# A change to a kernel

A Trainium2 kernel in Tile for eight cores. Each change is traced through the code before it is run; then its result is given, and at the end why.

## The reference

~~~python
import numpy as np
import jax
import jax.numpy as jnp
def _softmax(x, axis=-1):
    return jax.nn.softmax(x, axis=axis)
def _gelu(x):
    return jax.nn.gelu(x, approximate=True)
def _silu(x):
    return jax.nn.silu(x)
def _sigmoid(x):
    return jax.nn.sigmoid(x)
def _layernorm(x, axis=-1, eps=1e-05):
    m = jnp.mean(x, axis=axis, keepdims=True)
    v = jnp.var(x, axis=axis, keepdims=True)
    return (x - m) / jnp.sqrt(v + eps)
def _scatter_add(tgt, idx, src, axis=0):
    return tgt.at[idx].add(src)
def _segment_sum(src, seg, n):
    return jax.ops.segment_sum(src, seg, n)
kernel_name = 'mk_macaron_d1_jaxref_r8_ae3ad2'
def setup_float32(seed: int=0):
    np.random.seed(seed)
    _w = jnp.asarray
    def _L0_attn_setup():
        import jax, jax.numpy as jnp
        import numpy as np
        D_MODEL = 256
        N_HEAD = 16
        SEM_DIM = 128
        GEO_DIM = 128
        ATTN_DIM = 256
        ROPE_BASE = 10000.0
        def _rope(x, base=ROPE_BASE):
            S, d = (x.shape[-2], x.shape[-1])
            inv_freq = 1.0 / base ** (jnp.arange(0, d, 2, dtype=jnp.float32) / d)
            t = jnp.arange(S, dtype=jnp.float32)
            freqs = jnp.einsum('s,f->sf', t, inv_freq)
            cos, sin = (jnp.cos(freqs), jnp.sin(freqs))
            x1, x2 = (x[..., :d // 2], x[..., d // 2:])
            return jnp.concatenate([x1 * cos - x2 * sin, x1 * sin + x2 * cos], axis=-1).astype(x.dtype)
        def _split_heads(y, H):
            B, S, dim = y.shape
            return y.reshape(B, S, H, dim // H).transpose(0, 2, 1, 3)
        key = jax.random.key(0)
        ks = jax.random.split(key, 7)
        B, S = (2, 256)
        sd = 0.02
        return {'x': jax.random.normal(ks[0], (B, S, D_MODEL), dtype=jnp.float32), 'Wq_sem': jax.random.normal(ks[1], (SEM_DIM, D_MODEL), dtype=jnp.float32) * sd, 'Wk_sem': jax.random.normal(ks[2], (SEM_DIM, D_MODEL), dtype=jnp.float32) * sd, 'Wq_geo': jax.random.normal(ks[3], (GEO_DIM, D_MODEL), dtype=jnp.float32) * sd, 'Wk_geo': jax.random.normal(ks[4], (GEO_DIM, D_MODEL), dtype=jnp.float32) * sd, 'Wv': jax.random.normal(ks[5], (ATTN_DIM, D_MODEL), dtype=jnp.float32) * sd, 'Wo': jax.random.normal(ks[6], (D_MODEL, ATTN_DIM), dtype=jnp.float32) * sd}
    _L0_attn_in = _L0_attn_setup()
    def _L0_ffn_setup():
        import jax, jax.numpy as jnp
        import numpy as np
        L, N, E, H, K = (256, 8, 256, 1024, 8)
        key = jax.random.key(0)
        ks = jax.random.split(key, 6)
        return {'x': jax.random.normal(ks[0], (L, N, E), dtype=jnp.float32), 'proj1': jax.random.normal(ks[1], (H, E), dtype=jnp.float32) * 0.02, 'proj1_bias': jax.random.normal(ks[2], (H,), dtype=jnp.float32) * 0.02, 'proj2': jax.random.normal(ks[3], (E, H), dtype=jnp.float32) * 0.02, 'proj2_bias': jax.random.normal(ks[4], (E,), dtype=jnp.float32) * 0.02, 'gate_w': jax.random.normal(ks[5], (E, K), dtype=jnp.float32)}
    _L0_ffn_in = _L0_ffn_setup()
    _d = {'L0_attn_x': _L0_attn_in['x'], 'L0_attn_Wq_sem': _L0_attn_in['Wq_sem'], 'L0_attn_Wk_sem': _L0_attn_in['Wk_sem'], 'L0_attn_Wq_geo': _L0_attn_in['Wq_geo'], 'L0_attn_Wk_geo': _L0_attn_in['Wk_geo'], 'L0_attn_Wv': _L0_attn_in['Wv'], 'L0_attn_Wo': _L0_attn_in['Wo'], 'L0_ffn_proj1': _L0_ffn_in['proj1'], 'L0_ffn_proj1_bias': _L0_ffn_in['proj1_bias'], 'L0_ffn_proj2': _L0_ffn_in['proj2'], 'L0_ffn_proj2_bias': _L0_ffn_in['proj2_bias'], 'L0_ffn_gate_w': _L0_ffn_in['gate_w']}
    _x0 = _d['L0_attn_x']
    _d['L0_attn_x'] = jax.random.normal(jax.random.fold_in(jax.random.key(0), 1), (4, 1024, 256), dtype=_x0.dtype)
    del _x0
    return _d
def reference_float32(L0_attn_x, L0_attn_Wq_sem, L0_attn_Wk_sem, L0_attn_Wq_geo, L0_attn_Wk_geo, L0_attn_Wv, L0_attn_Wo, L0_ffn_proj1, L0_ffn_proj1_bias, L0_ffn_proj2, L0_ffn_proj2_bias, L0_ffn_gate_w):
    def _L0_attn_ref(x, Wq_sem, Wk_sem, Wq_geo, Wk_geo, Wv, Wo):
        import jax, jax.numpy as jnp
        import numpy as np
        D_MODEL = 256
        N_HEAD = 16
        SEM_DIM = 128
        GEO_DIM = 128
        ATTN_DIM = 256
        ROPE_BASE = 10000.0
        def _rope(x, base=ROPE_BASE):
            S, d = (x.shape[-2], x.shape[-1])
            inv_freq = 1.0 / base ** (jnp.arange(0, d, 2, dtype=jnp.float32) / d)
            t = jnp.arange(S, dtype=jnp.float32)
            freqs = jnp.einsum('s,f->sf', t, inv_freq)
            cos, sin = (jnp.cos(freqs), jnp.sin(freqs))
            x1, x2 = (x[..., :d // 2], x[..., d // 2:])
            return jnp.concatenate([x1 * cos - x2 * sin, x1 * sin + x2 * cos], axis=-1).astype(x.dtype)
        def _split_heads(y, H):
            B, S, dim = y.shape
            return y.reshape(B, S, H, dim // H).transpose(0, 2, 1, 3)
        B, S, _ = x.shape
        H = N_HEAD
        q_sem = _split_heads(x @ Wq_sem.T, H)
        k_sem = _split_heads(x @ Wk_sem.T, H)
        q_geo = _rope(_split_heads(x @ Wq_geo.T, H))
        k_geo = _rope(_split_heads(x @ Wk_geo.T, H))
        v = _split_heads(x @ Wv.T, H)
        q = jnp.concatenate([q_sem, q_geo], axis=-1)
        k = jnp.concatenate([k_sem, k_geo], axis=-1)
        scale = 1.0 / jnp.sqrt(jnp.asarray(q.shape[-1], dtype=jnp.float32))
        scores = jnp.einsum('bhqd,bhkd->bhqk', q, k).astype(jnp.float32) * scale
        causal = jnp.tril(jnp.ones((S, S), dtype=bool))
        scores = jnp.where(causal, scores, jnp.finfo(jnp.float32).min)
        attn = jax.nn.softmax(scores, axis=-1).astype(v.dtype)
        out = jnp.einsum('bhqk,bhkd->bhqd', attn, v)
        out = out.transpose(0, 2, 1, 3).reshape(B, S, ATTN_DIM)
        return out @ Wo.T
    def _L0_ffn_ref(x, proj1, proj1_bias, proj2, proj2_bias, gate_w):
        import jax, jax.numpy as jnp
        import numpy as np
        L, N, E, H, K = (256, 8, 256, 1024, 8)
        dst = jnp.argmax(jnp.einsum('lne,ek->lnk', x, gate_w), axis=-1)
        h = jax.nn.gelu(jnp.einsum('lne,he->lnh', x, proj1) + proj1_bias, approximate=False)
        out = jnp.einsum('lnh,eh->lne', h, proj2) + proj2_bias
        del dst
        return out
    x = L0_attn_x
    x = x + 0.5 * _L0_ffn_ref(_layernorm(x, axis=-1), L0_ffn_proj1, L0_ffn_proj1_bias, L0_ffn_proj2, L0_ffn_proj2_bias, L0_ffn_gate_w)
    x = x + _L0_attn_ref(_layernorm(x, axis=-1), L0_attn_Wq_sem, L0_attn_Wk_sem, L0_attn_Wq_geo, L0_attn_Wk_geo, L0_attn_Wv, L0_attn_Wo)
    x = x + 0.5 * _L0_ffn_ref(_layernorm(x, axis=-1), L0_ffn_proj1, L0_ffn_proj1_bias, L0_ffn_proj2, L0_ffn_proj2_bias, L0_ffn_gate_w)
    return x
_drawn_inputs = setup_float32
def setup_float32(seed=0):
    import zlib
    import numpy as np
    out = dict(_drawn_inputs(seed))
    spreads = {}
    factors = {'L0_attn_Wq_sem': 8.0,
     'L0_attn_Wk_sem': 8.0,
     'L0_attn_Wq_geo': 8.0,
     'L0_attn_Wk_geo': 8.0,
     'L0_attn_Wv': 6.493,
     'L0_attn_Wo': 6.297,
     'L0_ffn_proj1_bias': 7.984,
     'L0_ffn_proj2_bias': 2.934}
    for name, (base, spread) in spreads.items():
        noise = np.random.default_rng([zlib.crc32(name.encode()), seed]).standard_normal(out[name].shape)
        drawn = base * np.exp(spread * noise) if base else spread * noise
        out[name] = jnp.asarray(drawn.astype(out[name].dtype))
    for name, factor in factors.items():
        out[name] = (out[name] * factor).astype(out[name].dtype)
    return out
def setup_inputs():
    return {k: jnp.asarray(v).astype(jnp.bfloat16) for k, v in setup_float32(0).items()}
def reference(**inputs):
    out = reference_float32(**{k: v.astype(jnp.float32) for k, v in inputs.items()})
    return jax.tree.map(lambda v: v.astype(jnp.bfloat16), out)
~~~

## The kernel

This version passes the check below.

~~~python
import contextlib
import numpy as np
import ml_dtypes
from concourse import mybir, bass
from concourse.replica_groups import get_cc_xor_peer_info
BF = mybir.dt.bfloat16
F32 = mybir.dt.float32
ACTF = mybir.ActivationFunctionType
ALU = mybir.AluOpType
ET = mybir.EngineType
SHIFT = 32.0
def input_shard_spec():
    bat = ("core_a", "core_b")
    return {
        "L0_attn_x": (bat, "hbm", None),
        "L0_attn_Wq_sem": ("hbm", None),
        "L0_attn_Wk_sem": ("hbm", None),
        "L0_attn_Wq_geo": ("hbm", None),
        "L0_attn_Wk_geo": ("hbm", None),
        "L0_attn_Wv": ("hbm", None),
    }
def _constants():
    eye = np.eye(128, dtype=np.float32)
    pmq = np.zeros((2, 128, 128), np.float32)
    pmks = np.zeros((2, 128, 128), np.float32)
    pmkp = np.zeros((128, 128), np.float32)
    msum = np.zeros((2, 128, 128), np.float32)
    def rot(d):
        return (d + 4, -1.0) if d < 4 else (d - 4, 1.0)
    for h in range(8):
        g, j = divmod(h, 4)
        for d in range(8):
            sem, geo = h * 8 + d, 64 + h * 8 + d
            src, sign = rot(d)
            rsrc = 64 + h * 8 + src
            c = 32 * j
            pmq[g, sem, c + d] = 1.0
            pmq[g, geo, c + 8 + d] = 1.0
            pmq[g, rsrc, c + 16 + d] = sign
            pmks[g, sem, c + d] = 1.0
            pmkp[geo, h * 8 + d] = 1.0
            pmkp[rsrc, 64 + h * 8 + d] = sign
            for off in (8, 16):
                msum[g, h * 8 + d, c + off + d] = 1.0
                msum[g, 64 + h * 8 + d, c + off + d] = 1.0
    kk, qq = np.meshgrid(np.arange(128), np.arange(128), indexing="ij")
    mask = (qq >= kk).astype(np.float32)
    mats = [eye, pmq[0], pmq[1], pmkp, pmks[0], pmks[1], msum[0], msum[1], mask]
    cm = np.concatenate(mats, axis=1)
    inv = 1.0 / 10000.0 ** (np.arange(0, 8, 2, dtype=np.float64) / 8)
    th = np.arange(1024)[None, :] * inv[:, None]
    cos8 = np.concatenate([np.cos(th), np.cos(th)], 0)
    sin8 = np.concatenate([np.sin(th), np.sin(th)], 0)
    tq = np.zeros((128, 1024))
    for j in range(4):
        tq[32 * j : 32 * j + 8] = 1.0
        tq[32 * j + 8 : 32 * j + 16] = cos8
        tq[32 * j + 16 : 32 * j + 24] = sin8
    tk = np.concatenate([np.tile(cos8, (8, 1)), np.tile(sin8, (8, 1))], 0)
    b = ml_dtypes.bfloat16
    sel = np.kron(np.eye(8), np.ones((1, 128)))
    return cm.astype(b), np.concatenate([tq, tk], 1).astype(b), sel.astype(b)
def kernel(tc, ins, outs):
    nc = tc.nc
    out = outs[0]
    groups = [list(range(8))]
    cm_np, tab_np, sel_np = _constants()
    cm_d = nc.inline_tensor(cm_np, name="constmats")
    tab_d = nc.inline_tensor(tab_np, name="ropetabs")
    sel_d = nc.inline_tensor(sel_np, name="biassel")
    I = {k[3:]: v for k, v in ins.items()}
    pid = nc.partition_id()
    par = pid % 2
    with contextlib.ExitStack() as es:
        P1 = es.enter_context(tc.sbuf_pool(name="persist", bufs=1))
        WK = es.enter_context(tc.sbuf_pool(name="work", bufs=2))
        PP = es.enter_context(tc.sbuf_pool(name="pexp", bufs=5))
        PS = es.enter_context(tc.psum_pool(name="ps", bufs=2))
        def sb(shape, dt, name):
            return P1.tile(shape, dt, name=name)
        def pm(shape, dt, name):
            return PS.tile(shape, dt, name=name, tag="m")
        def po_(shape, dt, name):
            return PS.tile(shape, dt, name=name, tag="o")
        def psS(shape, dt, name):
            return PS.tile(shape, dt, name=name, tag="s")
        xT = [sb([128, 2, 2, 256], BF, f"xT{c}") for c in range(2)]
        x1own = sb([128, 4, 256], BF, "x1own")
        orcv = sb([128, 4, 128], BF, "orcv")
        every = sb([128, 8, 4, 256], BF, "every")
        x = sb([128, 4, 256], BF, "x")
        cm = sb([128, 9, 128], BF, "cm")
        tab = sb([128, 2, 2, 2, 256], BF, "tab")
        p1 = sb([128, 8, 256], BF, "p1")
        p2 = sb([128, 2, 1024], BF, "p2")
        b1r = sb([8, 128], BF, "b1r")
        b2 = sb([1, 256], BF, "b2")
        sel = sb([8, 1024], BF, "sel")
        aq = sb([128, 256], BF, "aq")
        ak = sb([128, 256], BF, "ak")
        av = sb([128, 256], BF, "av")
        wo = sb([128, 2, 2, 128], BF, "wo")
        cm_v = cm_d[:, :].rearrange("p (m c) -> p m c", c=128)
        x_v = I["attn_x"][0].rearrange("(t p) d -> p t d", p=128)
        p1_v = I["ffn_proj1"][:, :].rearrange("(t p) d -> p t d", p=128)
        nc.sync.dma_start(out=x[:, 0:2], in_=x_v[:, 0:2])
        nc.scalar.dma_start(out=cm[:, 0:1], in_=cm_v[:, 0:1])
        nc.scalar.dma_start(out=p1[:, 0:4], in_=p1_v[:, 0:4])
        nc.sync.dma_start(out=p1[:, 4:8], in_=p1_v[:, 4:8])
        nc.scalar.dma_start(out=x[:, 2:4], in_=x_v[:, 2:4])
        nc.sync.dma_start(out=b1r[:], in_=I["ffn_proj1_bias"][:].rearrange("(t p) -> t p", p=128))
        nc.sync.dma_start(out=p2[:], in_=I["ffn_proj2"][:, :].rearrange("(t p) d -> p t d", p=128))
        nc.sync.dma_start(out=cm[:, 1:], in_=cm_v[:, 1:])
        nc.sync.dma_start(out=aq[0:64], in_=I["attn_Wq_sem"][:, :])
        nc.sync.dma_start(out=aq[64:128], in_=I["attn_Wq_geo"][:, :])
        nc.sync.dma_start(out=ak[0:64], in_=I["attn_Wk_sem"][:, :])
        nc.sync.dma_start(out=ak[64:128], in_=I["attn_Wk_geo"][:, :])
        nc.sync.dma_start(out=av[:], in_=I["attn_Wv"][:, :])
        nc.sync.dma_start(out=b2[:], in_=I["ffn_proj2_bias"][:].rearrange("(o e) -> o e", o=1))
        nc.sync.dma_start(out=tab[:].rearrange("p m h c n -> p (m h c n)"), in_=tab_d[:, :])
        wo_v = I["attn_Wo"][:, :].rearrange("(t p) (g a) -> p t g a", p=128, a=128)
        nc.sync.dma_start(out=wo[:, :, 0], in_=wo_v[:, :, bass.ds(par, 1)].rearrange("p t g a -> p t (g a)"))
        nc.sync.dma_start(out=wo[:, :, 1], in_=wo_v[:, :, bass.ds(1 - par, 1)].rearrange("p t g a -> p t (g a)"))
        nc.sync.dma_start(out=sel[:], in_=sel_d[:, :])
        ident = cm[:, 0]
        mask = cm[:, 8]
        warm = sb([128, 128], BF, "warm")
        nc.vector.memset(warm[:], 0.0)
        halfones = sb([1, 128], BF, "halfones")
        nc.vector.memset(halfones[:], 0.5)
        nhalf = sb([128, 1], F32, "nhalf")
        nc.gpsimd.memset(nhalf[:], -0.5)
        shiftb = sb([128, 1], F32, "shiftb")
        nc.gpsimd.memset(shiftb[:], -SHIFT)
        v1 = [sb([128, 2, 8, 17], BF, f"v1_{i}") for i in range(4)]
        for i in range(4):
            nc.gpsimd.memset(v1[i][:, :, :, 16:17], 1.0)
        w1T = sb([128, 2, 1024], BF, "w1T")
        w2T = sb([128, 8, 256], BF, "w2T")
        b1 = sb([128, 8], F32, "b1")
        def norm_a(src):
            st = WK.tile([128, 6], F32, name="st", bufs=4)
            nc.vector.bn_stats(st[:], src)
            mv = WK.tile([128, 2], F32, name="mv", bufs=4)
            nc.vector.bn_aggr(mv[:], st[:])
            rs = WK.tile([128, 1], F32, name="rs", bufs=4)
            nc.gpsimd.tensor_scalar(rs[:], mv[:, 1:2], 1e-5, None, ALU.add)
            nc.gpsimd.tensor_tensor(rs[:], rs[:], nhalf[:], ALU.pow)
            return mv, rs
        def norm_b(src, dst, st):
            nc.vector.tensor_scalar(dst, src, st[0][:, 0:1], st[1][:], ALU.subtract, ALU.mult)
        def norm_tile(src, dst):
            norm_b(src, dst, norm_a(src))
        def transpose_tile(xn, ps, i):
            for kd in range(2):
                nc.tensor.transpose(ps[:, kd, i * 128 : i * 128 + 128], xn[:, kd * 128 : kd * 128 + 128], ident)
        front = tc.manual_schedule(engines={ET.PE, ET.Activation, ET.DVE})
        front.__enter__()
        with tc.collective(replica_groups=groups, shared_outs=[xT[0][:], xT[1][:], x1own[:], orcv[:], every[:]], sems=9) as cc:
            s_x0, s_x1, s_r, s_o0, s_o1, s_o2, s_o3, s_y0, s_y1 = cc.sems
            s_o = [s_o0, s_o1, s_o2, s_o3]
            def exchange(dst, src, sem, acquire):
                for arm in tc.SwitchCoreId([ET.Pool], n=128):
                    pi = get_cc_xor_peer_info(arm.logical, 1)
                    q = arm.logical % 2
                    cc.remote_dma(dst(q), src(q), remote_sem=sem, pid=pi.peer_pid, routing_id=pi.peer_routing_id, dma_engine_mask=pi.peer_dma_mask)
                    cc.wait_inc(sem, bin(pi.peer_dma_mask).count("1"), acquire=acquire)
            wp = po_([128, 128], F32, "warmps")
            for _ in range(40):
                nc.tensor.matmul(wp[:], warm[:], warm[:], start=True, stop=True)
            xn = sb([128, 4, 256], BF, "xn")
            ns = [norm_a(x[:, t]) for t in range(2)]
            for t in range(2):
                norm_b(x[:, t], xn[:, t], ns[t])
            xnT = sb([128, 2, 2, 256], BF, "xnT")
            def xn_chunk(c, eng):
                ps = po_([128, 2, 256], BF, "xTps")
                for i in range(2):
                    transpose_tile(xn[:, 2 * c + i], ps, i)
                if eng is nc.scalar:
                    nc.scalar.copy(xnT[:, c], ps[:])
                else:
                    nc.vector.tensor_copy(xnT[:, c], ps[:])
            scr = sb([128, 1], BF, "scr")
            nc.scalar.activation(scr[:], warm[:, 0:1], ACTF.Gelu)
            for hh in range(2):
                w1ps = psS([128, 2, 512], BF, "w1ps")
                for kd in range(2):
                    for h in range(4):
                        nc.tensor.transpose(w1ps[:, kd, h * 128 : h * 128 + 128], p1[:, 4 * hh + h, kd * 128 : kd * 128 + 128], ident)
                sl = slice(512 * hh, 512 * hh + 512)
                nc.scalar.copy(w1T[:, :, sl], w1ps[:])
                if hh == 0:
                    xn_chunk(0, nc.vector)
            tb = pm([128, 8], BF, "b1ps")
            nc.tensor.transpose(tb[:], b1r[:], ident[0:8, 0:8])
            nc.scalar.copy(b1[:], tb[:])
            ns = [norm_a(x[:, t]) for t in (2, 3)]
            for t in (2, 3):
                norm_b(x[:, t], xn[:, t], ns[t - 2])
            x1 = sb([128, 2, 2, 256], BF, "x1")
            hT = sb([128, 2, 8, 256], BF, "hT")
            def x1v(t):
                return x1[:, t % 2, t // 2]
            up_tiles = {}
            def up1(c, pr):
                if pr % 2 == 0:
                    up_tiles[c, pr // 2] = psS([128, 2, 512], F32, "up")
                ps = up_tiles[c, pr // 2][:, pr % 2]
                for i in range(2):
                    h = 2 * pr + i
                    for kd in range(2):
                        nc.tensor.matmul(ps[:, 256 * i : 256 * i + 256], w1T[:, kd, h * 128 : h * 128 + 128], xnT[:, c, kd], start=kd == 0, stop=kd == 1)
                for i in range(2):
                    h = 2 * pr + i
                    nc.scalar.activation(hT[:, c, h], ps[:, 256 * i : 256 * i + 256], ACTF.Gelu, bias=b1[:, h : h + 1])
            def dn1(c, i, hs, ps):
                for h in hs:
                    if h == 0:
                        nc.tensor.matmul(ps[:], halfones[:], b2[:], start=True, stop=False)
                    nc.tensor.matmul(ps[:], hT[:, c, h, i * 128 : i * 128 + 128], w2T[:, h], start=False, stop=h == 7)
            def attn_weights():
                for kd in range(2):
                    sl = slice(kd * 128, kd * 128 + 128)
                    t = po_([128, 2, 128], F32, "wps")
                    for g in range(2):
                        nc.tensor.matmul(t[:, g], aq[:, sl], cm[:, 1 + g], start=True, stop=True)
                    nc.vector.tensor_copy(wq[:, kd], t[:])
                    t = po_([128, 3, 128], F32, "wps2")
                    for m in range(3):
                        nc.tensor.matmul(t[:, m], ak[:, sl], cm[:, 3 + m], start=True, stop=True)
                    nc.vector.tensor_copy(wk[:, kd], t[:])
                t = po_([128, 2, 128], BF, "wvps")
                for kd in range(2):
                    nc.tensor.transpose(t[:, kd], av[:, kd * 128 : kd * 128 + 128], ident)
                nc.vector.tensor_copy(wv[:], t[:])
            wq = sb([128, 2, 2, 128], BF, "wq")
            wk = sb([128, 2, 3, 128], BF, "wk")
            wv = sb([128, 2, 128], BF, "wv")
            woT = sb([128, 2, 256], BF, "woT")
            for pr in range(4):
                up1(0, pr)
            for half in range(2):
                t = pm([128, 4, 256], BF, "w2ps")
                for h in range(4):
                    for e in range(2):
                        hh = half * 4 + h
                        nc.tensor.transpose(t[:, h, e * 128 : e * 128 + 128], p2[:, e, hh * 128 : hh * 128 + 128], ident)
                nc.vector.tensor_scalar(w2T[:, half * 4 : half * 4 + 4], t[:], 0.5, None, ALU.mult)
            xn_chunk(1, nc.vector)
            xn1 = sb([128, 4, 256], BF, "xn1")
            ns1 = {}
            def finish_a(t, ps):
                nc.vector.tensor_tensor(x1v(t), ps[:], x[:, t], ALU.add)
                ns1[t] = norm_a(x1v(t))
            def finish_b(t):
                norm_b(x1v(t), xn1[:, t], ns1[t])
            def x1_chunk(c):
                ps = po_([128, 2, 256], BF, "x1Tps")
                for i in range(2):
                    transpose_tile(xn1[:, 2 * c + i], ps, i)
                nc.vector.tensor_copy(xT[c][:, bass.ds(par, 1)].rearrange("p o k n -> p (o k) n"), ps[:])
                exchange(lambda q: xT[c][:, q], lambda q: xT[c][:, q], [s_x0, s_x1][c], [xT[c][:]])
            dn = [pm([128, 256], F32, "dn") for _ in range(2)]
            for pr in range(4):
                up1(1, pr)
                if pr == 0:
                    attn_weights()
                dn1(0, pr // 2, range(4 * (pr % 2), 4 * (pr % 2) + 4), dn[pr // 2])
                if pr % 2:
                    finish_a(pr // 2, dn[pr // 2])
            nc.scalar.activation(scr[:], warm[:, 0:1], ACTF.Exp)
            dn = [pm([128, 256], F32, "dn") for _ in range(2)]
            dn1(1, 0, range(8), dn[0])
            finish_b(0)
            finish_b(1)
            finish_a(2, dn[0])
            x1_chunk(0)
            dn1(1, 1, range(8), dn[1])
            finish_a(3, dn[1])
            finish_b(2)
            finish_b(3)
            qT = [sb([128, 2, 256], BF, f"qT{i}") for i in range(4)]
            kT = [sb([128, 2, 256], BF, f"kT{i}") for i in range(4)]
            kps = {}
            def proj_kp(half, c):
                ps = pm([128, 256], F32, "kpps")
                for kd in range(2):
                    nc.tensor.matmul(ps[:], wk[:, kd, 0], xT[c][:, half, kd], start=kd == 0, stop=kd == 1)
                kps[half, c] = WK.tile([128, 256], BF, name="kp")
                nc.vector.tensor_tensor(kps[half, c][:], ps[:], tab[:, 1, half, c], ALU.mult)
            def proj_q(half, c):
                ps = pm([128, 2, 256], F32, "qps")
                for g in range(2):
                    for kd in range(2):
                        nc.tensor.matmul(ps[:, g], wq[:, kd, g], xT[c][:, half, kd], start=kd == 0, stop=kd == 1)
                nc.vector.tensor_tensor(qT[2 * half + c][:], ps[:], tab[:, 0, half, c].unsqueeze(1).broadcast_to([128, 2, 256]), ALU.mult)
            def proj_v(half, c):
                ps = pm([128, 2, 8, 16], F32, "pv")
                for i in range(2):
                    for kd in range(2):
                        nc.tensor.matmul(ps[:, i], xT[c][:, half, kd, i * 128 : i * 128 + 128], wv[:, kd], start=kd == 0, stop=kd == 1)
                nc.vector.tensor_copy(v1[2 * half + c][:, :, :, 0:16], ps[:])
            def proj_k(half, c, eng=None):
                ps = pm([128, 2, 256], F32, "kps")
                for g in range(2):
                    for kd in range(2):
                        nc.tensor.matmul(ps[:, g], wk[:, kd, 1 + g], xT[c][:, half, kd], start=kd == 0, stop=False)
                    nc.tensor.matmul(ps[:, g], cm[:, 6 + g], kps[half, c][:], start=False, stop=True)
                if eng is None:
                    nc.vector.tensor_copy(kT[2 * half + c][:], ps[:])
                else:
                    nc.scalar.copy(kT[2 * half + c][:], ps[:])
            def wo_prep():
                t = pm([128, 2, 256], BF, "wops")
                for g in range(2):
                    for e in range(2):
                        nc.tensor.transpose(t[:, g, e * 128 : e * 128 + 128], wo[:, e, g], ident)
                nc.vector.tensor_copy(woT[:], t[:])
            proj_kp(0, 0)
            proj_q(0, 0)
            proj_k(0, 0, nc.scalar)
            proj_v(0, 0)
            x1_chunk(1)
            exchange(lambda q: x1own[:, 2 * q : 2 * q + 2], lambda q: x1[:, 1 - q], s_r, [x1own[:]])
            nc.vector.tensor_copy(
                x1own[:, bass.ds(par * 2, 2)], x1[:, bass.ds(par, 1)].rearrange("p o s d -> p (o s) d")
            )
            front.__exit__(None, None, None)
            es.enter_context(tc.manual_schedule(engines={ET.PE, ET.Activation}))
            o2 = sb([128, 4, 2, 128], BF, "o2")
            oown = sb([128, 4, 128], BF, "oown")
            rall = sb([128, 8, 8], F32, "rall")
            y = sb([128, 4, 256], BF, "y")
            x2 = sb([128, 4, 256], BF, "x2")
            def kblk(g, kb):
                return kT[kb // 2][:, g, kb % 2 * 128 : kb % 2 * 128 + 128]
            def qblk(g, t):
                return qT[t // 2][:, g, t % 2 * 128 : t % 2 * 128 + 128]
            def tile_units(t):
                units = []
                for jp in range(2):
                    slots = [(g, kb) for g in range(2) for kb in range(t + 1)]
                    units += [(t, jp, slots[c : c + 4]) for c in range(0, len(slots), 4)]
                return [(u, i == 0, i == len(units) - 1) for i, u in enumerate(units)]
            units = [u for t in range(8) for u in tile_units(t)]
            state = {}
            po = {}
            def scores(i):
                if i >= len(units):
                    return
                (t, jp, ch), _, _ = units[i]
                s = psS([128, 2, 4, 128], F32, "s")
                for k, (g, kb) in enumerate(ch):
                    for e in range(2):
                        r = slice(32 * (2 * jp + e), 32 * (2 * jp + e) + 32)
                        nc.tensor.matmul(s[:, e, k], kblk(g, kb)[r], qblk(g, t)[r], start=True, stop=True)
                state[i] = s
            def softexp(i):
                (t, jp, ch), _, _ = units[i]
                n = len(ch)
                s = state[i]
                p = PP.tile([128, 2, 4, 128], BF, name="p")
                nc.scalar.activation(p[:, :, 0:n], s[:, :, 0:n], ACTF.Exp, bias=shiftb[:], scale=0.25)
                for k, (g, kb) in enumerate(ch):
                    if kb == t:
                        nc.vector.tensor_tensor(p[:, :, k], p[:, :, k], mask.unsqueeze(1).broadcast_to([128, 2, 128]), ALU.mult)
                state[i] = p
            def values(i):
                if i < 0:
                    return
                (t, jp, ch), first, last = units[i]
                if first:
                    po[t] = po_([128, 8, 17], F32, "po")
                p = state.pop(i)
                for k, (g, kb) in enumerate(ch):
                    for e in range(2):
                        h = 4 * g + 2 * jp + e
                        nc.tensor.matmul(
                            po[t][:, h], p[:, e, k], v1[kb // 2][:, kb % 2, h], start=first and k == 0 and e == 0,
                            stop=last and k == len(ch) - 1 and e == 1, skip_group_check=True,
                        )
                if last:
                    nc.vector.reciprocal(rall[:, t], po[t][:, :, 16])
                    nc.vector.tensor_tensor(
                        o2[:, t // 2, t % 2].rearrange("p (h d) -> p h d", d=16),
                        po[t][:, :, 0:16],
                        rall[:, t].unsqueeze(2).broadcast_to([128, 8, 16]),
                        ALU.mult,
                    )
                    if t % 2:
                        swap(t // 2)
            def swap(s):
                exchange(lambda q: orcv[:, s], lambda q: o2[:, s, 1 - q], s_o[s], [orcv[:, s]])
                nc.vector.tensor_copy(oown[:, s : s + 1], o2[:, s, bass.ds(par, 1)])
            xn2 = sb([128, 4, 256], BF, "xn2")
            xnT2 = sb([128, 2, 512], BF, "xnT2")
            hT2 = sb([128, 8, 384], BF, "hT2")
            def out_proj(s):
                tp = pm([128, 2, 128], BF, "oT")
                nc.tensor.transpose(tp[:, 0], oown[:, s], ident)
                nc.tensor.transpose(tp[:, 1], orcv[:, s], ident)
                oT = WK.tile([128, 2, 128], BF, name="oTs")
                nc.vector.tensor_copy(oT[:], tp[:])
                return oT
            def out_proj2(s, oT):
                ps = pm([128, 256], F32, "wo")
                for g in range(2):
                    nc.tensor.matmul(ps[:], oT[:, g], woT[:, g], start=g == 0, stop=g == 1)
                nc.vector.tensor_tensor(x2[:, s], ps[:], x1own[:, s], ALU.add)
                norm_tile(x2[:, s], xn2[:, s])
            def x2_transpose(s):
                ps = pm([128, 2, 128], BF, "x2T")
                transpose_tile(xn2[:, s], ps, 0)
                nc.vector.tensor_copy(xnT2[:, :, s * 128 : s * 128 + 128], ps[:])
            def up2(h, ps):
                for kd in range(2):
                    nc.tensor.matmul(ps, w1T[:, kd, h * 128 : h * 128 + 128], xnT2[:, kd, 0:384], start=kd == 0, stop=kd == 1)
                nc.scalar.activation(hT2[:, h], ps, ACTF.Gelu, bias=b1[:, h : h + 1])
            def dn2(s):
                ps = pm([128, 256], F32, "dn2")
                nc.tensor.matmul(ps[:], halfones[:], b2[:], start=True, stop=False)
                for h in range(8):
                    nc.tensor.matmul(ps[:], hT2[:, h, s * 128 : s * 128 + 128], w2T[:, h], start=False, stop=h == 7)
                nc.vector.tensor_tensor(y[:, s], ps[:], x2[:, s], ALU.add)
            def gather(a, b, sem):
                for arm in tc.SwitchCoreId([ET.Pool], n=128):
                    r = arm.logical % 8
                    if r == 0:
                        n = 0
                        for k in range(1, 8):
                            q = get_cc_xor_peer_info(arm.logical + k, k)
                            n += bin(q.peer_dma_mask).count("1")
                        cc.wait_inc(sem, n, acquire=[every[:, :, a:b]])
                    else:
                        pi = get_cc_xor_peer_info(arm.logical, r)
                        cc.remote_dma(
                            every[:, r, a:b], y[:, a:b], remote_sem=sem, pid=pi.peer_pid, routing_id=pi.peer_routing_id, dma_engine_mask=pi.peer_dma_mask
                        )
            def store(a, b, engs):
                et = {nc.sync: ET.SP, nc.scalar: ET.Activation}
                for arm in tc.SwitchCoreId([et[e] for e in engs], n=128):
                    if arm.logical % 8 == 0:
                        for r in range(8):
                            v = out[r // 2].rearrange("(s two q) d -> two q s d", two=2, q=128)[r % 2][:, a:b]
                            engs[r % len(engs)].dma_start(out=v, in_=y[:, a:b] if r == 0 else every[:, r, a:b])
            extras = {}
            def at(t, i, fn):
                n0 = len([u for u in units if u[0][0] < t])
                extras.setdefault(n0 + i, []).append(fn)
            tmp = {}
            def op_a(s):
                tmp[s] = out_proj(s)
            def op_b(s):
                out_proj2(s, tmp[s])
            at(0, 0, lambda: proj_kp(1, 0))
            at(0, 0, lambda: proj_q(1, 0))
            at(0, 1, lambda: proj_kp(0, 1))
            at(0, 1, lambda: proj_q(0, 1))
            at(0, 1, lambda: proj_k(0, 1))
            at(0, 1, lambda: proj_v(0, 1))
            at(1, 1, lambda: proj_k(1, 0))
            at(2, 0, lambda: proj_v(1, 0))
            at(2, 1, lambda: wo_prep())
            at(2, 2, lambda: proj_kp(1, 1))
            at(2, 3, lambda: proj_q(1, 1))
            at(3, 0, lambda: proj_k(1, 1))
            at(3, 1, lambda: proj_v(1, 1))
            at(4, 0, lambda: op_a(0))
            at(4, 1, lambda: op_b(0))
            at(4, 4, lambda: x2_transpose(0))
            at(6, 0, lambda: op_a(1))
            at(6, 1, lambda: op_b(1))
            at(6, 3, lambda: x2_transpose(1))
            at(6, 4, lambda: op_a(2))
            at(6, 5, lambda: op_b(2))
            at(6, 7, lambda: x2_transpose(2))
            def gelu_block():
                for h4 in range(2):
                    s = psS([128, 2, 512], F32, "up2s")
                    for i in range(2):
                        up2(4 * h4 + i, s[:, i, 0:384])
                    for i in range(2, 4):
                        ps = pm([128, 384], F32, "up2")
                        up2(4 * h4 + i, ps[:])
            at(7, 2, lambda: dn2(0))
            at(7, 3, lambda: dn2(1))
            at(7, 4, lambda: dn2(2))
            at(7, 4, lambda: gather(0, 3, s_y0))
            at(7, 4, lambda: store(0, 3, [nc.sync]))
            gelu_at = 32
            scores(0)
            scores(1)
            for i in range(len(units)):
                softexp(i)
                if i == gelu_at:
                    values(i - 1)
                    gelu_block()
                    scores(i + 2)
                    for fn in extras.get(i, []):
                        fn()
                    continue
                scores(i + 2)
                values(i - 1)
                for fn in extras.get(i, []):
                    fn()
            ups = psS([128, 8, 128], F32, "up3")
            for b in range(2):
                nc.tensor.matmul(ups[:, 4 * b : 4 * b + 4], b1r[:], sel[:, 512 * b : 512 * b + 512], start=True, stop=False, skip_group_check=True)
            values(len(units) - 1)
            op_a(3)
            op_b(3)
            x2_transpose(3)
            ps = pm([128, 256], F32, "dn3")
            nc.tensor.matmul(ps[:], halfones[:], b2[:], start=True, stop=False)
            hT3 = sb([128, 8, 128], BF, "hT3")
            for b in range(2):
                for h in range(4 * b, 4 * b + 4):
                    for kd in range(2):
                        nc.tensor.matmul(
                            ups[:, h], w1T[:, kd, h * 128 : h * 128 + 128], xnT2[:, kd, 384:512], start=False,
                            stop=h % 4 == 3 and kd == 1, skip_group_check=True,
                        )
                nc.scalar.activation(hT3[:, 4 * b : 4 * b + 4], ups[:, 4 * b : 4 * b + 4], ACTF.Gelu)
            for h in range(8):
                nc.tensor.matmul(ps[:], hT3[:, h], w2T[:, h], start=False, stop=h == 7)
            nc.vector.tensor_tensor(y[:, 3], ps[:], x2[:, 3], ALU.add)
            gather(3, 4, s_y1)
            store(3, 4, [nc.sync, nc.scalar])
~~~

## The check

Each version is built for the chip and then run in the instruction-level simulator with its race detector on. The run must end, and the outputs must be finite and agree with the reference within bounds. A version can fail by a data race, a semaphore race, a deadlock, NaN or inf, wrong values, a read of memory that it has not written, or a refusal by the build. The simulator fills memory that was never written with NaN and refuses most reads of bytes that still belong to an earlier tile. Tile gives a tile its slot at its first write; tiles of one tag take their slots in the order in which the code first writes them, while other ready work may be reordered; a deadlock over slots is found when the kernel is built.

## Change 1, to the kernel above

~~~diff
--- before.py
+++ after.py
@@ -75,15 +75,18 @@
         P1 = es.enter_context(tc.sbuf_pool(name="persist", bufs=1))
         WK = es.enter_context(tc.sbuf_pool(name="work", bufs=2))
         PP = es.enter_context(tc.sbuf_pool(name="pexp", bufs=5))
-        PS = es.enter_context(tc.psum_pool(name="ps", bufs=2))
+        fes = contextlib.ExitStack()
+        PS = [fes.enter_context(tc.psum_pool(name="psf", bufs=2))]
         def sb(shape, dt, name):
             return P1.tile(shape, dt, name=name)
         def pm(shape, dt, name):
-            return PS.tile(shape, dt, name=name, tag="m")
+            return PS[0].tile(shape, dt, name=name, tag="m")
         def po_(shape, dt, name):
-            return PS.tile(shape, dt, name=name, tag="o")
+            return PS[0].tile(shape, dt, name=name, tag="o")
         def psS(shape, dt, name):
-            return PS.tile(shape, dt, name=name, tag="s")
+            return PS[0].tile(shape, dt, name=name, tag="s")
+        def pu(shape, dt, name):
+            return PS[0].tile(shape, dt, name=name, tag="u", bufs=4)
         xT = [sb([128, 2, 2, 256], BF, f"xT{c}") for c in range(2)]
         x1own = sb([128, 4, 256], BF, "x1own")
         orcv = sb([128, 4, 128], BF, "orcv")
@@ -124,6 +127,8 @@
         nc.sync.dma_start(out=sel[:], in_=sel_d[:, :])
         ident = cm[:, 0]
         mask = cm[:, 8]
+        warmr = sb([128, 512], BF, "warmr")
+        nc.gpsimd.memset(warmr[:], 0.0)
         warm = sb([128, 128], BF, "warm")
         nc.vector.memset(warm[:], 0.0)
         halfones = sb([1, 128], BF, "halfones")
@@ -184,7 +189,7 @@
             scr = sb([128, 1], BF, "scr")
             nc.scalar.activation(scr[:], warm[:, 0:1], ACTF.Gelu)
             for hh in range(2):
-                w1ps = psS([128, 2, 512], BF, "w1ps")
+                w1ps = pu([128, 2, 512], BF, "w1ps")
                 for kd in range(2):
                     for h in range(4):
                         nc.tensor.transpose(w1ps[:, kd, h * 128 : h * 128 + 128], p1[:, 4 * hh + h, kd * 128 : kd * 128 + 128], ident)
@@ -202,11 +207,8 @@
             hT = sb([128, 2, 8, 256], BF, "hT")
             def x1v(t):
                 return x1[:, t % 2, t // 2]
-            up_tiles = {}
             def up1(c, pr):
-                if pr % 2 == 0:
-                    up_tiles[c, pr // 2] = psS([128, 2, 512], F32, "up")
-                ps = up_tiles[c, pr // 2][:, pr % 2]
+                ps = pu([128, 512], F32, "up")
                 for i in range(2):
                     h = 2 * pr + i
                     for kd in range(2):
@@ -327,6 +329,8 @@
                 x1own[:, bass.ds(par * 2, 2)], x1[:, bass.ds(par, 1)].rearrange("p o s d -> p (o s) d")
             )
             front.__exit__(None, None, None)
+            fes.close()
+            PS[0] = es.enter_context(tc.psum_pool(name="psa", bufs=2, reuse_waits="tile"))
             es.enter_context(tc.manual_schedule(engines={ET.PE, ET.Activation}))
             o2 = sb([128, 4, 2, 128], BF, "o2")
             oown = sb([128, 4, 128], BF, "oown")
@@ -346,6 +350,9 @@
             units = [u for t in range(8) for u in tile_units(t)]
             state = {}
             po = {}
+            pot = {}
+            def keep_clock(t, n):
+                nc.tensor.matmul(pot[t][:, 136 : 136 + n], warm[:], warmr[:, 0:n], start=False, stop=False, skip_group_check=True)
             def scores(i):
                 if i >= len(units):
                     return
@@ -371,7 +378,8 @@
                     return
                 (t, jp, ch), first, last = units[i]
                 if first:
-                    po[t] = po_([128, 8, 17], F32, "po")
+                    pot[t] = po_([128, 512], F32, "po")
+                    po[t] = pot[t][:, 0:136].rearrange("p (h d) -> p h d", d=17)
                 p = state.pop(i)
                 for k, (g, kb) in enumerate(ch):
                     for e in range(2):
@@ -439,11 +447,18 @@
                         )
             def store(a, b, engs):
                 et = {nc.sync: ET.SP, nc.scalar: ET.Activation}
+                ov = out[:, :, :].rearrange("b (s two q) d -> b q s two d", two=2, q=128)
+                ev = every[:].rearrange("q (b two) s d -> b q s two d", two=2)
                 for arm in tc.SwitchCoreId([et[e] for e in engs], n=128):
                     if arm.logical % 8 == 0:
-                        for r in range(8):
-                            v = out[r // 2].rearrange("(s two q) d -> two q s d", two=2, q=128)[r % 2][:, a:b]
-                            engs[r % len(engs)].dma_start(out=v, in_=y[:, a:b] if r == 0 else every[:, r, a:b])
+                        engs[0].dma_start(out=ov[0, :, a:b, 0], in_=y[:, a:b])
+                        engs[-1].dma_start(out=ov[0, :, a:b, 1], in_=every[:, 1, a:b])
+                        for bb in range(1, 4):
+                            if b - a == 1:
+                                engs[bb % len(engs)].dma_start(out=ov[bb, :, a], in_=ev[bb, :, a])
+                            else:
+                                for tw in range(2):
+                                    engs[bb % len(engs)].dma_start(out=ov[bb, :, a:b, tw], in_=ev[bb, :, a:b, tw])
             extras = {}
             def at(t, i, fn):
                 n0 = len([u for u in units if u[0][0] < t])
@@ -483,12 +498,13 @@
                     for i in range(2, 4):
                         ps = pm([128, 384], F32, "up2")
                         up2(4 * h4 + i, ps[:])
-            at(7, 2, lambda: dn2(0))
-            at(7, 3, lambda: dn2(1))
-            at(7, 4, lambda: dn2(2))
-            at(7, 4, lambda: gather(0, 3, s_y0))
-            at(7, 4, lambda: store(0, 3, [nc.sync]))
-            gelu_at = 32
+            at(7, 3, lambda: dn2(0))
+            at(7, 4, lambda: dn2(1))
+            at(7, 5, lambda: dn2(2))
+            at(7, 5, lambda: gather(0, 3, s_y0))
+            at(7, 5, lambda: store(0, 3, [nc.sync]))
+            gelu_at = 34
+            ups = {}
             scores(0)
             scores(1)
             for i in range(len(units)):
@@ -502,28 +518,34 @@
                     continue
                 scores(i + 2)
                 values(i - 1)
+                if i > 1 and not units[i - 1][2]:
+                    keep_clock(units[i - 1][0][0], 300)
+                    keep_clock(units[i - 1][0][0], 300)
                 for fn in extras.get(i, []):
                     fn()
-            ups = psS([128, 8, 128], F32, "up3")
-            for b in range(2):
-                nc.tensor.matmul(ups[:, 4 * b : 4 * b + 4], b1r[:], sel[:, 512 * b : 512 * b + 512], start=True, stop=False, skip_group_check=True)
+            def prefill(b):
+                ups[b] = psS([128, 4, 128], F32, "up3")
+                nc.tensor.matmul(ups[b][:], b1r[:], sel[:, 512 * b : 512 * b + 512], start=True, stop=False, skip_group_check=True)
+            prefill(0)
             values(len(units) - 1)
+            prefill(1)
+            dn3 = pm([128, 256], F32, "dn3")
+            nc.tensor.matmul(dn3[:], halfones[:], b2[:], start=True, stop=False)
             op_a(3)
             op_b(3)
             x2_transpose(3)
-            ps = pm([128, 256], F32, "dn3")
-            nc.tensor.matmul(ps[:], halfones[:], b2[:], start=True, stop=False)
-            hT3 = sb([128, 8, 128], BF, "hT3")
+            hT3 = [sb([128, 4, 128], BF, f"hT3{b}") for b in range(2)]
             for b in range(2):
-                for h in range(4 * b, 4 * b + 4):
+                for h in range(4):
+                    hh = 4 * b + h
                     for kd in range(2):
                         nc.tensor.matmul(
-                            ups[:, h], w1T[:, kd, h * 128 : h * 128 + 128], xnT2[:, kd, 384:512], start=False,
-                            stop=h % 4 == 3 and kd == 1, skip_group_check=True,
+                            ups[b][:, h], w1T[:, kd, hh * 128 : hh * 128 + 128], xnT2[:, kd, 384:512], start=False,
+                            stop=h == 3 and kd == 1, skip_group_check=True,
                         )
-                nc.scalar.activation(hT3[:, 4 * b : 4 * b + 4], ups[:, 4 * b : 4 * b + 4], ACTF.Gelu)
+                nc.scalar.activation(hT3[b][:], ups[b][:], ACTF.Gelu)
             for h in range(8):
-                nc.tensor.matmul(ps[:], hT3[:, h], w2T[:, h], start=False, stop=h == 7)
-            nc.vector.tensor_tensor(y[:, 3], ps[:], x2[:, 3], ALU.add)
+                nc.tensor.matmul(dn3[:], hT3[h // 4][:, h % 4], w2T[:, h], start=False, stop=h == 7)
+            nc.vector.tensor_tensor(y[:, 3], dn3[:], x2[:, 3], ALU.add)
             gather(3, 4, s_y1)
             store(3, 4, [nc.sync, nc.scalar])
~~~

### Trace

1. Hunks in order.
 - The PSUM pool becomes `psf`, held in `fes`, with a new tag "u" (`bufs=4`); helpers go through `PS[0]`.
 - `warmr` [128,512] is set to zero on GpSimd.
 - `w1ps` moves from tag "s" to "u".
 - `up1` takes one [128,512] F32 tile of "u" per `pr`.
 - After `front.__exit__`, `fes.close()` and a second pool `psa` with `reuse_waits="tile"`.
 - `po` becomes a view of a 512-column `pot`; `keep_clock` writes columns 136 onward.
 - `store` groups its DMAs by batch.
 - `dn2`, gather and store move one unit later; `gelu_at` goes from 32 to 34.
 - The tail has two `up3` tiles, an earlier `dn3`, and two `hT3` tiles.

2. PSUM space. In `psf`, "m" peaks at `qps` [128,2,256] F32, 2048 bytes, one bank, two slots. "o" peaks at `wps2`, 1536 bytes, one bank, two slots. "u" is 2048 bytes, four slots. Does anything in the front still ask for "s"? `w1ps` and `up` were its only users there, and both moved. Total 2+2+4 = 8 banks. In `psa`, "m" is 2, "o" is 2 (`pot` 2048 bytes), and "s" is [128,2,4,128] F32, 4096 bytes, two slots, 4 banks. Total 8 again. Both pools together would need 16, but `fes.close()` precedes the second. It fits exactly.

3. Tag "u". First writes go `w1ps` twice, then eight `up`. `up1(0,0)` and `up1(0,1)` take the free two; `up1(0,2)` needs the first `w1ps`, whose reader `nc.scalar.copy(w1T...)` stands earlier on ScalarE. `up1(1,0)` needs a slot read by the Gelus of `up1(0,0)`, also earlier. Within one tile, the second `start=True` clears bits of the whole bank, as the Trainium skill's PSUM page states, but the first half's group of two matmuls is already complete, and its data stay. No ring.

4. Pool change. Could the first `scores` write land on bytes that a front tile still owns? Readers of late front tiles are DVE and ScalarE instructions traced before `fes.close()`: the copy of `x1Tps`, `proj_v`'s copy into `v1`, and so on. None of them depends on `scores`, so a wait for each old tile can always be met. Later `proj_*` calls look up `PS[0]` at call time and reach `psa`; `kps` holds SBUF tiles, so nothing carries a `psf` tile across. What `reuse_waits="tile"` does inside the builder is not printed; by its name the wait is per tile, and the lines give no ground for a lost one.

5. `keep_clock`. Columns 136 to 436 of 512 stay within the bank. Operands: `warm` [128,128] and `warmr[:, 0:300]`, both bf16 in SBUF, both memset before. Bits: unit counts are 2,2,4,4,6,6,8,8, total 40, tiles starting at 0,2,4,8,12,18,24,32. At i=2, unit 1 is last of t=0, skipped. At i=3, `values(2)` creates `pot[1]`, its first matmul has `start=True` and clears the bank's bits; `keep_clock(1)` then finds clear bits in 136:436 and overwrites with zero, the second adds zero. No start, so columns 0:136 keep their bits and partial sums. At i=39, unit 38 is not last; the write goes to the live `pot[7]`. At i=34 the `continue` skips it.

6. Could a `keep_clock` write meet the DVE read of the same bank? The reciprocal of tile t comes after its last `values`, and no `keep_clock(t)` follows that: the condition is `not units[i - 1][2]`. For t=7, `values(39)` runs after the loop, with nothing behind it on `pot[7]`. The next tile's `pot` is a different slot, and t+2 waits for the release. `po[t][:, :, 16]` reads only the first 136 columns, so unwritten columns 436:512 are never read.

7. `gelu_at = 34`. `xnT2` 0:384 is complete after `x2_transpose(2)` at 24+7 = 31. At i=34 softexp(34) has freed one "s" slot; s(35) holds the other until the next iteration. The two `up2s` tiles must use the freed slot in turn: the second waits for Gelus that come earlier on ScalarE. A strict rotation would block on s(35), but the old code at 32 had the same live set and built, so a free slot is chosen. `scores(36)` follows. `dn2` at 35, 36, 37 reads `hT2` written at 34; the gather at 37 comes after `dn2(2)`.

8. Tail slots. After i=39 both "s" tiles have been read, so `prefill(0)` and `prefill(1)` each take one, 2048 bytes, one bank; rhs is 512 columns of `sel`, K=8. `dn3` now holds one "m" slot open to the end while `oT`, `wo` and `x2T` pass through. Is one slot enough? `oT` is copied by DVE before the `wo` matmuls, which need that copy anyway; `wo` is read by the add feeding `xn2`, needed by `x2T`. Each wait points to earlier work, and the free-slot choice of step 7 keeps `wo` off `dn3`. No deadlock.

9. Tail values. `ups[b][:, h]` uses `w1T` block `hh = 4*b+h` and no start, so it adds to the bias. `hT3[h // 4][:, h % 4]` matches `w2T[:, h]`. `dn3` keeps its bias because the intervening starts fall in other banks.

10. `store`. `ov` is [4,128,4,2,256]: row s*256+two*128+q, the old mapping with r = 2b+two. `ov[0,:,a:b,0]` takes `y`; `two=1` takes `every[:,1]`. For bb=1..3, `ev[bb]` reads `every` rows 2bb and 2bb+1, thus 2..7; row 0 is never read, which matters because nobody writes it. `ev` names b before the partition dim, but an integer index drops b, leaving q as dim 0 in the DMA: [128,2,256] on both sides at a=3, [128,3,256] at a=0. The DMA page's rule that partitions come from dim 0 is kept. The acquire covers `every[:, :, a:b]`, so the loads wait as before. Queues: bb=1 and 3 on scalar, 2 on sync in the last call, both listed in the switch.

11. Weighing. No certain fault was found. The riskiest new accesses are psa's first writes over psf's banks, and the zero writes into the open `po` bank; the second is closed by `start=False` and columns from 136, the first by every old reader being traced before `fes.close()`. The forecast is a pass, with leftover doubt on the pool option and the reordered SBUF view.

Verdict before the run: it passes the check (chance of passing: 82 in 100).

### Result

The version passed the check.

## Why change 1 passed

A near version gave wrong values:

~~~text
AssertionError: relative error 7.174543e-01 > 2e-2
assert 0.7174543419868241 < 0.02
~~~

From that version to this one:

~~~diff
--- before.py
+++ after.py
@@ -353,5 +353,5 @@
             pot = {}
             def keep_clock(t, n):
-                nc.tensor.matmul(pot[t][:, 136 : 136 + n], warm[:], warmr[:, 0:n], start=True, stop=True, skip_group_check=True)
+                nc.tensor.matmul(pot[t][:, 136 : 136 + n], warm[:], warmr[:, 0:n], start=False, stop=False, skip_group_check=True)
             def scores(i):
                 if i >= len(units):
~~~

The easiest place to break is the bank shared by two uses. `pot[t]` is one [128,512] F32 tile, exactly one 2 KiB bank; `po[t]` accumulates in columns 0:136 while `keep_clock` writes 136:436 between two `values` calls.

The deciding rule is in the Trainium skill's PSUM page: a `start=True` matmul clears the written bits of the whole bank in the quadrants it writes, whatever columns it names. A later matmul without start then overwrites where a bit is clear. With `start=False`, `keep_clock` leaves the bits of 0:136 as they are, set where a head already holds a partial sum. Its zeros overwrite, then add, outside the columns that `po` reads.

The near version differs only in `start=True, stop=True`, so the `relative error 7.174543e-01` comes from that line. From the code, damage needs a head split over two units. At t=2, jp=0, unit 0 holds (0,0), (0,1), (0,2), (1,0) and unit 1 holds (1,1), (1,2). Heads 4 and 5 lose key block 0, in the sums and in column 16 alike, which likely explains finite but wrong values. Tiles 0, 1 and 3 split no head; 2, 4, 5, 6 and 7 do. The message names no tile.

The trace in hindsight. The forecast was right. Step 5 decided it: `start=False`, columns from 136, and the bits left by the first `values` matmul of each tile. Step 3 had already stated the whole-bank clearing rule. Step 6 closed the DVE read through `not units[i - 1][2]`.



Steps 4, 7 and 8 rested partly on unprinted builder behaviour: the meaning of `reuse_waits="tile"`, and the choice of a free slot over strict rotation. The pass shows that neither did harm in this build: no slot cycle was found, and no read of another tile's bytes was reported. It does not tell what the option means. The reordered SBUF view of `every`, left as a doubt in step 11, gave right values in the simulator. A chip was not run.

To carry over. When a filler matmul is put into spare columns of a PSUM bank that holds an open accumulation, check its start flag: on trn2 start clears the written bits of the whole bank in the quadrants written, so disjoint columns do not protect the partial sums.
